# A change to a kernel

A Trainium2 kernel in raw Bass. Each change is traced through the code before it is run; then its result is given, and at the end why.

## The inputs

From the reference program:

~~~python
kernel_name = 'mk_flamingo_gated_d1_seqx_r2_8cf811'
~~~

The reference program's inputs, by name, type and shape:

~~~text
x: float32 [2, 2048, 512]
ctx_1024: float32 [2, 77, 512]
mask_BxS_ff1: float32 [2, 2048]
mask_BxS2_ik0: int32 [2, 77]
g_xattn: float32 [1]
g_ffn: float32 [1]
L0_xattn_Ws: float32 [512, 512]
L0_xattn_W: float32 [512, 512]
L0_xattn_w: float32 [512, 1]
L0_xattn_b: float32 [1, 512]
L0_xattn_Wcw: float32 [1, 512]
L0_xattn_bcw: float32 [1]
L0_xattn_Wcb: float32 [1, 512]
L0_xattn_bcb: float32 [1]
L0_ffn_clip_x: float32 [1]
L0_ffn_clip_down: float32 [1]
L0_ffn_w_gate: float32 [1408, 512]
L0_ffn_w_up: float32 [1408, 512]
L0_ffn_w_down: float32 [512, 1408]
~~~

## The kernel

This version passes the check below. Parts that the changes do not touch are left out, as marked.

~~~python
import math
import concourse.bass as bass
from concourse import mybir
from contextlib import ExitStack
def flamingo_gated_block(nc, x, ctx_in, q_mask, g_xattn, g_ffn, Ws, W, w, b, Wcw, bcw, Wcb, bcb,
                         clip_x, clip_down, w_gate, w_up, w_down, out, h_spill):
    f32 = mybir.dt.float32
    bf16 = mybir.dt.bfloat16
    i32 = mybir.dt.int32
    i16 = mybir.dt.int16
    ALU = mybir.AluOpType
    ACT = mybir.ActivationFunctionType
    AX = mybir.AxisListType.X
    B, S, D = x.shape
    T = ctx_in.shape[1]
    I = w_gate.shape[0]
    P = 128
    TILES = B * S // P
    BT = S // P
    EC = D // P
    IC = I // P
    RB = B * S // 512
    BTL = 4
    SLOTS = 6
    SPILLED = RB - SLOTS
    NEG = -1e30
    PAD = -3e38
    EPS = 1e-5
    QMAX = 127.0
    MAGIC = 12582912.0
    XSLOT = 7
    STAGE = EC * T
    PER_B, PIECES = STAGE, 2 * STAGE
    SLOT, NSLOT = 3 * S, 3
    EARLY, FIRST = 9, 6
    PHASES = B * EC
    GROUPS = (3, 4, 4, 4, 4, 4, 4, 4)
    MASK_STEPS = 1 + PHASES + sum(len(set(GROUPS[ph:ph + EC])) for ph in range(0, PHASES, EC))
    LIMIT = 10.5
    NG = sum(GROUPS)
    GMAX = max(GROUPS)
    GROUP0 = [sum(GROUPS[:ph]) for ph in range(PHASES + 1)]
    T0 = 4 * GROUPS[0]
    PHASE_OF = [ph for ph in range(PHASES) for _ in range(GROUPS[ph])]
    POOLED = [g + 1 < NG and PHASE_OF[g] // EC == PHASE_OF[g + 1] // EC for g in range(NG)]
    POOLED_TO = [sum(POOLED[:g]) for g in range(NG + 1)]
    TAILS_TO = [g - POOLED_TO[g] for g in range(NG + 1)]
    KG = -(-T // 32)
    Q4 = 4
    assert S == Q4 * 512 and B == 2 and D == Q4 * P and T <= 32 * KG
    x_rows = x.rearrange("b s d -> (b s) d")
    out_rows = out.rearrange("b s d -> (b s) d")
    x_tiles = x_rows.rearrange("(t p) d -> p t d", p=P)
    stack = ExitStack()
    with stack:
        def sb(name, shape, dt=f32):
            return stack.enter_context(nc.sbuf_tensor(name, shape, dt))
        def sem(name):
            return stack.enter_context(nc.semaphore(name))
# ... lines 60 to 64 left out
        poly = [ring[:, k * S:(k + 1) * S] for k in (3, 4)]
# ... lines 66 to 80 left out
        FIT = EC * I // D
        def x_first(i):
            return early[:, i * D:(i + 1) * D] if i < FIT else late[:, (i - FIT) * D:(i - FIT + 1) * D]
        aux = sb("aux", [P, 7680])
# ... lines 85 to 90 left out
        prods = [aux[:, at:at + 2 * Q4 * KG * 32].rearrange("p (c t n) -> p c t n", c=2, t=Q4) for at in (6272, 4096)]
        sd_bc = aux[:, 4096:4608].rearrange("p (k c) -> p k c", k=EC)
        xqT = aux[:, 0:2048].bitcast(bf16).rearrange("p (s k r) -> p s k r", s=2, k=EC)
        xt = aux[:, 2048:3584].rearrange("p (s c) -> p s c", s=3)
        xu = aux[:, 3584:4096].bitcast(i16).rearrange("p (s c) -> p s c", s=2)
        xres = [aux[:, c:c + D] for c in (3072, 2048, 2560, 0, 512, 1024, 1536)]
        x1 = aux[:, 3584:5632].rearrange("p (s c) -> p s c", s=4)
        sg = aux[:, 4608:5632].rearrange("p (s c) -> p s c", s=2)
        xq = aux[:, 5632:6144].bitcast(bf16).rearrange("p (s c) -> p s c", s=2)
        y = aux[:, 5632:7168].rearrange("p (s c) -> p s c", s=3)
        scol = aux[:, 7168:7680]
        E_HOME = [ring[:, 8 * S:9 * S], late[:, 0:S]] * 2 + [ring[:, 8 * S:9 * S], aux[:, 2048:4096]] * 2
        coef = aux[:, 7040:7040 + PHASES * 4 * GMAX].rearrange("p (s m g) -> p s m g", s=PHASES, m=4)
        wterm = aux[:, 7168:7168 + PHASES * 16 * GMAX].rearrange("p (s m g i) -> p s m g i", s=PHASES, m=4, g=GMAX)
        ident = sb("ident", [P, P])
        identb = sb("identb", [P, P], bf16)
        bcast = sb("bcast", [P, P])
        atxt = sb("atxt", [P, EC, B * T])
        crow = sb("crow", [P, 2, B, KG * 32])
        wslide = sb("wslide", [P, EC, 63])
        ctab = sb("ctab", [P, EC, B, 4 * GMAX])
        cpair = sb("cpair", [P, 2, EC, GMAX, 2])
        XPAD = 4 * GMAX - 4
        xflat = sb("xflat", [P, 8 * (XPAD + 32)])
# ... lines 115 to 149 left out
        sd = sb("sd", [P, EC])
        hm = xflat[:, 96:96 + RB * IC]
        ps = stack.enter_context(nc.psum_tensor("ps", [P, 8 * 512], f32))
        def bank(k):
            return ps[:, k * 512:(k + 1) * 512]
        def bankb(k):
            return bank(k).bitcast(bf16)
        TB, FB, WB, AB, SOFTB = (3, 4), (5, 6), (7, 4), (2, 7, 7, 7), ((3, 4, 3, 4), (3, 4, 5, 6))
# ... lines 158 to 164 left out
        wq_ready = sem("wq_ready")
# ... lines 166 to 187 left out
        scored = sem("scored")
# ... lines 189 to 200 left out
        ctab_ready = sem("ctab_ready")
        table_step = sem("table_step")
        coef_ready = sem("coef_ready")
        slide_ready = sem("slide_ready")
        e_raw = sem("e_raw")
        e_ready = sem("e_ready")
        poly_step = sem("poly_step")
        recip_ready = sem("recip_ready")
        lead_ready = sem("lead_ready")
        tail_ready = sem("tail_ready")
        pooled_ready = sem("pooled_ready")
        first_done = sem("first_done")
        prod_ready = sem("prod_ready")
        tanh_done = sem("tanh_done")
        shifted = sem("shifted")
        exp_done = sem("exp_done")
        soft_done = sem("soft_done")
        ws_ready = sem("ws_ready")
        xq_ready = sem("xq_ready")
        xq_transposed = sem("xq_transposed")
        up_done = sem("up_done")
        xqT_ready = sem("xqT_ready")
        xqT_in = sem("xqT_in")
# ... lines 224 to 243 left out
        wq_transposed = sem("wq_transposed")
        wq_copied = sem("wq_copied")
        mstd_step = sem("mstd_step")
        sd_spread = sem("sd_spread")
# ... lines 248 to 256 left out
        NC = len(cuts)
        def later(at):
            return at + 3
        BEHIND = 12
        def slot(a):
            return ring[:, a % 3 * S:(a % 3 + 1) * S]
        def slot_free(a):
            return ACT_AT[a - 3] + 1 if a >= 3 else a + 1
        MAX0_AT = {14 + 2 * i: i for i in range(BT)}
        TEXT_AT = {10 + 6 * (e - 1): e for e in range(1, EC)}
        BIAS_AT = {later(at): e for at, e in TEXT_AT.items()}
        CTAB_AT = 34
        CROW_AT, MASK_AT = 27, 10
        STATS_AT = {84 + 4 * i: i for i in range(BT)}
        CHAIN_AT = {148 + 2 * k: k for k in range(2)}
        NORM_AT = {172 + 6 * i: i for i in range(BT)}
        MAX1_AT = {at + 2: i for at, i in NORM_AT.items()}
        TRANS_AT = {at + BEHIND: i for at, i in NORM_AT.items()}
        COPY_AT = {later(at): i for at, i in TRANS_AT.items()}
        FEATS, FEAT_AT = [], {}
        for ph in range(B * EC):
# ... lines 278 to 283 left out
        def feats_for(ph):
            return sum(bt * EC + e <= ph for bt, e, part, _, _ in FEATS)
        JOBS = [("gu", i) for i in range(IC)] + [("d", i) for i in range(EC)]
        NJOB = len(JOBS)
        JOB_AT = (50, 66, 100, 268, 290, 390, 406, 422, 438, 454, 470, 486, 502, 518, 532)
        QUANT_AT = {at + k: (job, k) for job, at in enumerate(JOB_AT) for k in range(4)}
        WT_AT = {at + 3 + BEHIND + h: (job, h) for job, at in enumerate(JOB_AT) for h in range(2)}
        WCOPY_AT = {later(at + 4 + BEHIND): job for job, at in enumerate(JOB_AT)}
        WT_BYTES = [16 if kind == "d" else 32 for kind, _ in JOBS]
        RHO_AT = {PER_B + k: (0, k) for k in range(KG)}
        TSCORE_AT = {PER_B + at: (0, c) for c, at in enumerate((18, 22, 50, 56))}
        SHIFT_AT = {PER_B + at: (0, c) for c, at in enumerate((22, 27, 54, 60))}
        EXP_AT = {at + BEHIND + 4: f for at, f in SHIFT_AT.items()}
        SUMS_AT = {PER_B + at: (0, c) for c, at in enumerate((46, 52, 78, 84))}
        MSTD_AT, SD_AT, SCOL_AT = 520, 545, PIECES - 10
        EXP_E_AT = {13: 0}
        for ph in range(1, PHASES):
            fed = max(at for at, (n, k) in FEAT_AT.items() if n == feats_for(ph) - 1)
            EXP_E_AT[later(fed) + 8] = ph
        EXP_P = {ph: p for p, ph in EXP_E_AT.items()}
        def make_plan():
            step, exp_e, clamp = 1.9, 1.9, 1.25
            poly, recip, prod, pooled = 8.35, 12.87, 2.25, 4.65
            lag, clock, free, pool_free = 2.5, 0.0, 8.0, 0.0
            acts, terms, ops, ends, starts = [], [], [], [], []
            for ph in range(PHASES):
                bt = ph // EC
                starts.append(clock)
                clock += exp_e
                for t in range(4 * GROUPS[ph], T):
                    if len(acts) >= EARLY:
                        clock += step
                    acts.append((bt, clock, ("act", ph, t)))
                if ph % EC == EC - 1:
                    ends.append(clock)
            starts.append(clock)
            def when(p):
                ph, skip = p // T, EARLY if p < T else 0
                return starts[ph] + (starts[ph + 1] - starts[ph]) * (p % T - skip) / (T - skip)
# ... lines 323 to 326 left out
            def run(cost):
                nonlocal free
                while chores and chores[0][0] <= free:
                    free += chores.pop(0)[1]
                at, free = free, free + cost
                return at
# ... lines 333 to 364 left out
            def key(at):
                return next((p for p, late_at in enumerate(times) if late_at >= at), len(times) - 1)
            return [what for _, _, what in items], [(key(at), k, g) for at, k, g in ops]
        PLAN, X_OPS = make_plan()
        assert len(PLAN) == PIECES and all(k[0] == "act" for k in PLAN[:EARLY])
        ACT_NO, POS, FIRST_ACT, ACTS_TO = {}, {}, {}, [0] * (PHASES + 1)
        OPENS = {}
# ... lines 372 to 383 left out
        ACT_AT = {a: p for p, a in ACT_NO.items()}
        NACT = len(ACT_NO)
        assert all(p < POS[g, 0 if k in ("poly", "recip") else k] for p, k, g in X_OPS)
        FEAT_COPY_AT = {}
        for at, (f, k) in FEAT_AT.items():
            if k == EC - 1:
                ph = FEATS[f][0] * EC + FEATS[f][1]
                FEAT_COPY_AT.setdefault(max(later(at), FIRST_ACT.get(ph - 1, 0) + 2), []).append((f, ph))
        def tails_done(eng, g):
            if POOLED[g]:
                eng.wait_ge(pooled_ready, 2 * POOLED_TO[g + 1])
            else:
                eng.wait_ge(tail_ready, 2 * TAILS_TO[g + 1])
        def store_out(sp, n):
            rb, j = order2[n // 4], n % 4
            sp.wait_ge(y_ready, n + 1)
            sp.dma_start(out_rows[(4 * rb + j) * P:(4 * rb + j + 1) * P, :], y[:, n % 3, :])\
              .then_inc(out_stored[n % 3], 16)
        def tail_products(c):
            e3 = e_sb[:, c, :].rearrange("p (r t) -> p r t", r=Q4)
            return prods[c % 2], e3, crow[:, :, 1, :]
        @block.sync
        def _(sp):
            def x_pair(g):
                for i in (2 * g, 2 * g + 1):
                    sp.dma_start(x_first(i), x_rows[i * P:(i + 1) * P, :]).then_inc(x_in[g], 16)
            x_pair(0)
            x_pair(1)
            sp.dma_start(w_sb[:, :, 0:P], W.rearrange("(k p) e -> p k e", p=P)[:, :, 0:P]).then_inc(w_in[0], 16)
            sp.dma_start(ws_sb[:, :, 0:P], Ws.rearrange("(k p) e -> p k e", p=P)[:, :, 0:P]).then_inc(ws_in[0], 16)
            for g in range(2, BT // 2):
# ... lines 415 to 417 left out
            def x_again(n):
                i = n % BT
                sp.dma_start(xs[:, i % 4, :], x_rows[(BT + i) * P:(BT + i + 1) * P, :]).then_inc(xs_in[i % 4], 16)
            def weight_in(job):
                kind, row = JOBS[job]
                if kind == "d":
                    sp.dma_start(wstage[:, :], w_down[row * P:(row + 1) * P, :]).then_inc(wt_in, 16)
                else:
                    sp.dma_start(wstage[:, 0:D], w_gate[row * P:(row + 1) * P, :]).then_inc(wt_in, 16)
                    sp.dma_start(wstage[:, D:2 * D], w_up[row * P:(row + 1) * P, :]).then_inc(wt_in, 16)
# ... lines 428 to 432 left out
            for p in range(PIECES):
# ... lines 434 to 442 left out
                if p in QUANT_AT and QUANT_AT[p][1] == 3 and QUANT_AT[p][0] + 1 < NJOB:
                    sp.wait_ge(wq_ready, QUANT_AT[p][0] + 1)
                    weight_in(QUANT_AT[p][0] + 1)
            sp.wait_ge(max_ready, BT)
            sp.wait_ge(xn_transposed, TILES)
            sp.wait_ge(pooled_ready, 2 * POOLED_TO[NG])
            sp.wait_ge(tail_ready, 2 * TAILS_TO[NG])
            def transpose_in(n):
                rb, j = n // 4, n % 4
                sp.wait_ge(xq_ready, n + 1)
                if n > 4:
                    sp.wait_ge(xqT_in, 16 * (n - 4))
                if rb >= 2 and j == 0:
                    sp.wait_ge(up_done, IC * (rb - 1))
                sp.dma_start_transpose(xqT[:, rb % 2, :, j * P:(j + 1) * P], xq[:, n % 2, :]).then_inc(xqT_in, 16)
# ... lines 458 to 470 left out
            def residual_in(n):
                rb, j = order2[n // 4], n % 4
                if n < 3:
                    sp.wait_ge(xu_ready, TILES - 2 + n)
                elif n < XSLOT:
                    sp.wait_ge(up_done, IC * (RB - 1 if n < 5 else RB))
                else:
                    sp.wait_ge(x1_ready, n - XSLOT + 1)
                sp.dma_start(xres[n % XSLOT], x_rows[(4 * rb + j) * P:(4 * rb + j + 1) * P, :])\
                  .then_inc(xr_in[n % XSLOT], 16)
            AHEAD = 4
# ... lines 482 to 502 left out
        def _(pool):
            nc.gpsimd.memset(ident[:, :], 0.0).then_inc(pool_step, 1)
            nc.gpsimd.memset(wslide[:, :, :], 0.0).then_inc(pool_step, 1)
            pool.wait_ge(pool_step, 2)
            nc.gpsimd.affine_select(out=ident[:, :], in_=ident[:, :], compare_op=ALU.not_equal, fill=1.0,
                                    base=0, pattern=[[-1, P]], channel_multiplier=1).then_inc(pool_step, 1)
            pool.wait_ge(pool_step, 3)
            nc.gpsimd.tensor_copy(identb[:, :], ident[:, :]).then_inc(consts_ready, 1)
            nc.gpsimd.memset(crow[:, :, :, :], 0.0).then_inc(consts_ready, 1)
            nc.gpsimd.memset(bcast[:, :], 1.0).then_inc(consts_one, 1)
            nc.gpsimd.memset(xslide, 0.0).then_inc(consts_one, 1)
            pool.wait_ge(cols_ready, 1)
            nc.gpsimd.tensor_copy(wslide[:, :, 31:32], wcol.unsqueeze(2)).then_inc(wslide_ready, 1)
            nc.gpsimd.tensor_scalar(wneg[:, :], wcol, -2.0, None, ALU.mult).then_inc(table_step, 1)
            nc.gpsimd.tensor_copy(wcb_bc, cwcol.unsqueeze(3).to_broadcast([P, 2, EC, P])).then_inc(wc_spread, 1)
            for c, src in enumerate((g_xattn, g_ffn, clip_x, clip_down, bcw, bcb)):
                pool.dma_start(scal[:, c:c + 1], src.partition_broadcast(P)).then_inc(scal_in, 16)
            for part in range(Q4):
                for k in range(KG):
# ... lines 522 to 525 left out
            def clamp_text(e):
                pool.wait_ge(atxt_ready, e + 1)
                nc.gpsimd.tensor_scalar(ctab[:, e, :, :],
                                        atxt[:, e, :].rearrange("p (b t) -> p b t", b=B)[:, :, 0:4 * GMAX],
                                        -LIMIT, LIMIT, ALU.max, ALU.min).then_inc(text_clamped, 1)
            def tables(bt, e0, e1):
                n, ph0 = e1 - e0, EC * bt + e0
                def tt(out, a, b, op):
                    nc.gpsimd.tensor_tensor(out, a, b, op).then_inc(table_step, 1)
                    steps[0] += 1
                    pool.wait_ge(table_step, steps[0])
                pool.wait_ge(ctab_ready, 1 if e1 == 1 else 2)
                ones = bcast[:, 0:n * GMAX].rearrange("p (e g) -> p e g", e=n)
                c = ctab[:, e0:e1, bt, :].rearrange("p e (g q i) -> p e g q i", q=2, i=2)
                w = wterm[:, ph0:ph0 + n, :, :, :].rearrange("p e m g (q i) -> p e m g q i", q=2)
                sm, pr, co = cpair[:, 0, 0:n, :, :], cpair[:, 1, 0:n, :, :], coef[:, ph0:ph0 + n, :, :]
                for q in range(2):
                    tt(sm[:, :, :, q], c[:, :, :, q, 0], c[:, :, :, q, 1], ALU.add)
                    tt(pr[:, :, :, q], c[:, :, :, q, 0], c[:, :, :, q, 1], ALU.mult)
                tt(co[:, :, 3, :], sm[:, :, :, 0], sm[:, :, :, 1], ALU.add)
                tt(co[:, :, 0, :], pr[:, :, :, 0], pr[:, :, :, 1], ALU.mult)
                tt(co[:, :, 2, :], sm[:, :, :, 0], sm[:, :, :, 1], ALU.mult)
                tt(co[:, :, 2, :], co[:, :, 2, :], pr[:, :, :, 0], ALU.add)
                tt(co[:, :, 2, :], co[:, :, 2, :], pr[:, :, :, 1], ALU.add)
                tt(w[:, :, 0, :, 0, 0], pr[:, :, :, 0], sm[:, :, :, 1], ALU.mult)
                tt(w[:, :, 0, :, 1, 0], pr[:, :, :, 1], sm[:, :, :, 0], ALU.mult)
                tt(co[:, :, 1, :], w[:, :, 0, :, 0, 0], w[:, :, 0, :, 1, 0], ALU.add)
                for q in range(2):
                    for i in range(2):
                        tt(w[:, :, 1, :, q, i], c[:, :, :, q, i], pr[:, :, :, 1 - q], ALU.mult)
                        tt(w[:, :, 2, :, q, i], c[:, :, :, q, i], sm[:, :, :, 1 - q], ALU.mult)
                        tt(w[:, :, 2, :, q, i], w[:, :, 2, :, q, i], pr[:, :, :, q], ALU.add)
                        tt(w[:, :, 1, :, q, i], w[:, :, 1, :, q, i], w[:, :, 0, :, q, 0], ALU.add)
                        tt(w[:, :, 3, :, q, i], c[:, :, :, q, i], ones, ALU.mult)
                for q in range(2):
                    for i in range(2):
                        tt(w[:, :, 0, :, q, i], co[:, :, 0, :], ones, ALU.mult)
                for e in range(e0, e1):
                    row = wterm[:, EC * bt + e, :, :, :]
                    nc.gpsimd.tensor_scalar(row, row, wneg[:, e:e + 1], None, ALU.mult).then_inc(coef_ready, 1)
            def slide(g):
                ph = PHASE_OF[g]
                pool.wait_ge(coef_ready, ph + 1)
                if g >= 2:
                    pool.wait_ge(scored, POS[g - 2, 3] + 1)
                nc.gpsimd.tensor_copy(xslide[:, g % 2, :, XPAD:XPAD + 4], wterm[:, ph, :, g - GROUP0[ph], :])\
                  .then_inc(slide_ready, 1)
            def pooled_terms(g):
                ph = PHASE_OF[g]
                e = E_HOME[ph]
                pool.wait_ge(lead_ready, g + 1)
                if g:
                    pool.wait_ge(scored, POS[g - 1, 3] + 1)
                pool.wait_ge(poly_step, 4 * (g + 1) + 4)
                nc.gpsimd.tensor_tensor(terms[1], terms[0], e, ALU.mult).then_inc(pooled_ready, 1)
                pool.wait_ge(pooled_ready, 2 * POOLED_TO[g] + 1)
                nc.gpsimd.tensor_tensor(terms[2], terms[1], e, ALU.mult).then_inc(pooled_ready, 1)
            clamp_text(0)
            pool.wait_ge(consts_one, 2)
            tables(0, 0, 1)
            slide(0)
            slide(1)
            for e in range(1, EC):
                clamp_text(e)
            for g in range(NG):
                if POOLED[g]:
                    pooled_terms(g)
                if g == 0:
                    tables(0, 1, EC)
                if g == 1:
                    tables(1, 0, EC)
                if g + 2 < NG:
                    slide(g + 2)
            pool.wait_ge(scol_ready, 1)
            for c in range(Q4):
                products, e3, cr = tail_products(c)
                pool.wait_ge(exp_done, Q4 + c + 1)
                if c >= 2:
                    pool.wait_ge(soft_step, 3 * Q4 + c - 1)
                nc.gpsimd.tensor_tensor(products, e3.unsqueeze(1).to_broadcast([P, 2, Q4, KG * 32]),
                                        cr.unsqueeze(2).to_broadcast([P, 2, Q4, KG * 32]), ALU.mult)\
                  .then_inc(prod_ready, 1)
        @block.scalar
        def _(act):
# ... lines 610 to 615 left out
            def copy_first(i):
                act.wait_ge(xn_transposed, i + 1)
                nc.scalar.activation(xnT[:, :, i * P:(i + 1) * P], bank(TB[i % 2]).rearrange("p (k c) -> p k c", k=EC),
                                     ACT.Identity).then_inc(xnT_ready, 1)
            def copy_feat_first(part):
                act.wait_ge(projected, part + 1)
                nc.scalar.activation(feat[:, 0, part * 512:(part + 1) * 512], bank(FB[part % 2]), ACT.Identity)\
                  .then_inc(feat_ready, 1)
            def c_table(e0, e1):
                act.wait_ge(text_clamped, e1)
                nc.scalar.activation(ctab[:, e0:e1, :, :], ctab[:, e0:e1, :, :], ACT.Exp, scale=-2.0)\
                  .then_inc(ctab_ready, 1)
            def early_tanh(part, t0, t1):
                act.wait_ge(feat_ready, part + 1)
                act.wait_ge(atxt_ready, 1)
                cols = slice(part * 512, (part + 1) * 512)
                for t in range(t0, t1):
                    last = nc.scalar.activation(ring[:, t * S + part * 512:t * S + part * 512 + 512], feat[:, 0, cols], ACT.Tanh, bias=atxt[:, 0, T0 + t:T0 + t + 1])
                    if part == Q4 - 1:
                        last.then_inc(early_done, 1)
# ... lines 636 to 665 left out
            def exp_scores(bt, c):
                act.wait_ge(shifted, Q4 * bt + c + 1)
                es = e_sb[:, c, :]
                nc.scalar.activation(es, es, ACT.Exp).then_inc(exp_done, 1)
            def exp_e(ph):
                act.wait_ge(feat_ready, feats_for(ph))
                if ph == 0:
                    act.wait_ge(scored, EARLY)
                if ph == 1:
                    act.wait_ge(first_done, 1)
# ... lines 676 to 682 left out
            for p in range(EARLY, PIECES):
# ... lines 684 to 689 left out
                if p in ACT_NO:
                    _, ph, t = PLAN[p]
                    a, bt, e = ACT_NO[p], ph // EC, ph % EC
                    if p == FIRST_ACT[ph]:
                        act.wait_ge(feat_ready, feats_for(ph))
                        act.wait_ge(atxt_ready, e + 1)
                    act.wait_ge(scored, slot_free(a))
                    nc.scalar.activation(slot(a), feat[:, ph % 2, :], ACT.Tanh,
                                         bias=atxt[:, e, bt * T + t:bt * T + t + 1]).then_inc(tanh_done, 1)
            act.wait_ge(masks_step, MASK_STEPS)
            act.wait_ge(scored, PIECES)
            nc.scalar.activation(rho_sb[:, 1, :], bank(1), ACT.Identity, bias=negm[:, 1, 1:2]).then_inc(rho_copied, 1)
            for c in range(Q4):
# ... lines 703 to 710 left out
            def scale_x(n):
                act.wait_ge(xt_in[n % 3], 16 * (n // 3 + 1))
                if n >= 2:
                    act.wait_ge(xq_ready, n - 1)
                nc.scalar.activation(xu[:, n % 2, :], xt[:, n % 3, :], ACT.Identity, bias=beta[:, n:n + 1],
                                     scale=alpha[:, n:n + 1]).then_inc(xu_ready, 1)
            def copy_xqT(n):
                rb, j = n // 4, n % 4
                act.wait_ge(xq_transposed, n + 1)
                nc.scalar.activation(xqT[:, rb % 2, :, j * P:(j + 1) * P],
                                     bankb(6 + n % 2)[:, 0:D].rearrange("p (k c) -> p k c", k=EC),
                                     ACT.Identity).then_inc(xqT_ready, 1)
# ... lines 723 to 740 left out
            def scale_h(q, j):
                if q >= SLOTS and j == 0:
                    act.wait_ge(h_loaded[q - SLOTS], 16 * NC)
                part = h_slots[:, slot2[q], :, j * P:(j + 1) * P]
                nc.scalar.activation(h_int[:, slot2[q], :, j, 0:P], part, ACT.Copy, scale=gmax[:, 3:4]).then_inc(hu_ready, 1)
            def residual(n):
                rb, j = order2[n // 4], n % 4
                g = 4 * rb + j
                act.wait_ge(xr_in[n % XSLOT], 16 * (n // XSLOT + 1))
                if n >= 4:
                    act.wait_ge(y_ready, n - 3)
                nc.scalar.activation(x1[:, n % 4, :], xres[n % XSLOT], ACT.Identity, bias=resB[:, g:g + 1],
                                     scale=resA[:, g:g + 1]).then_inc(x1_ready, 1)
# ... lines 754 to 761 left out
        def _(dve):
            steps = [0]
            def link(ins):
                steps[0] += 1
                ins.then_inc(dve_step, 1)
                dve.wait_ge(dve_step, steps[0])
            v = nc.vector
            def move(dst, src):
                return v.tensor_scalar(dst, src, 1.0, None, ALU.mult)
            def chained(lead, ops):
                for k, op in enumerate(ops):
                    if lead + k:
                        dve.wait_ge(dve_chain, lead + k)
                    ins = op()
                    ins.then_inc(dve_chain, 1)
            def rsqrt_ops(o, a, t, q):
                return [lambda: v.tensor_scalar(o.bitcast(i32), a.bitcast(i32), -0.5, float(0x5f3759df),
                                                ALU.mult, ALU.add),
                        lambda: v.tensor_tensor(t, o, o, ALU.mult),
                        lambda: v.tensor_tensor(t, t, a, ALU.mult),
                        lambda: v.scalar_tensor_tensor(q, t, -10.0 / 3.0, t, ALU.add, ALU.mult),
                        lambda: v.scalar_tensor_tensor(o, q, 5.0, o, ALU.add, ALU.mult),
                        lambda: v.tensor_tensor(t, o, o, ALU.mult),
                        lambda: v.scalar_tensor_tensor(t, t, -0.5 * 0.375 ** 3, a, ALU.mult, ALU.mult),
                        lambda: v.scalar_tensor_tensor(o, t, 1.5 * 0.375, o, ALU.add, ALU.mult)]
            def mean_rstd_ops(s):
                st, mn, rs = bn[:, s, :], mean[:, s], rstd[:, s]
                a, c, q = ta[:, s], tb[:, s], var[:, s]
                return [lambda: v.tensor_tensor(mn, st[:, :, 1], st[:, :, 4], ALU.add),
                        lambda: v.tensor_scalar(mn, mn, 0.5, None, ALU.mult),
                        lambda: v.tensor_tensor(a, st[:, :, 1], st[:, :, 4], ALU.subtract),
                        lambda: v.scalar_tensor_tensor(a, a, 0.25, a, ALU.mult, ALU.mult),
                        lambda: v.scalar_tensor_tensor(c, st[:, :, 2], D * EPS, st[:, :, 5], ALU.add, ALU.add),
                        lambda: v.scalar_tensor_tensor(c, c, 1.0 / D, a, ALU.mult, ALU.add)] + rsqrt_ops(rs, c, a, q)
            STAT = 6 + 8
            def stats_of(src, i):
                v.bn_stats(bn[:, i, :], src).then_inc(stats_ready, 1)
            def block_stats(first, n, turn):
                dve.wait_ge(stats_ready, first + n)
                chained(STAT * turn, mean_rstd_ops(slice(first, first + n)))
            def normalise(buf, i, turn):
                dve.wait_ge(dve_chain, STAT * (turn + 1))
                v.tensor_scalar(buf, buf, mean[:, i:i + 1], rstd[:, i:i + 1], ALU.subtract, ALU.mult)\
                 .then_inc(xn_ready, 1)
            def row_max(buf, i):
                dve.wait_ge(xn_ready, i + 1)
                return v.tensor_reduce(mxn[:, i:i + 1], buf, AX, ALU.max, apply_absolute_value=True)
# ... lines 809 to 814 left out
            def first_stats(g0, g1, turn):
                for g in range(g0, g1):
                    dve.wait_ge(x_in[g], 32)
                    for i in (2 * g, 2 * g + 1):
                        stats_of(x_first(i), i)
                block_stats(2 * g0, 2 * (g1 - g0), turn)
                for i in range(2 * g0, 2 * g1):
                    normalise(x_first(i), i, turn)
            def text_bias(e):
                dve.wait_ge(txt_projected, e + 1)
                v.tensor_scalar(atxt[:, e, :], bank(AB[e])[:, 0:B * T],
                                bcol[:, e:e + 1], None, ALU.add).then_inc(atxt_ready, 1)
            first_stats(0, 2, 0)
            first_stats(2, 4, 1)
# ... lines 829 to 835 left out
            def half_sum(half):
                rows = slice(half * S // 2, (half + 1) * S // 2)
                for t in range(FIRST, EARLY):
                    v.tensor_scalar(ring[:, t * S:(t + 1) * S][:, rows], feat[:, 0, rows], atxt[:, 0, T0 + t:T0 + t + 1], None,
                                    ALU.add).then_inc(half_sums, 1)
# ... lines 841 to 848 left out
            def masks():
# ... lines 850 to 857 left out
                for ph, size in enumerate(GROUPS):
# ... lines 859 to 869 left out
                    for part in range(Q4):
                        rows = slice(32 * part, 32 * part + 4 * size)
                        shifted_mask = negm[rows, 0, ph // EC:ph // EC + 1]
                        last = v.tensor_scalar(shifted_mask, shifted_mask, wsum_to[rows, ph:ph + 1], None, ALU.add)
                    last.then_inc(masks_step, 1)
                    n += 1
                    dve.wait_ge(masks_step, n)
            dve.wait_ge(consts_ready, 2)
            def x_poly(g):
                ph = PHASE_OF[g]
                j = g - GROUP0[ph]
                e, d = E_HOME[ph], poly[g % 2]
                if g == GROUP0[ph]:
                    dve.wait_ge(e_raw, ph + 1)
                    v.tensor_scalar(e, e, math.exp(-2 * LIMIT), math.exp(2 * LIMIT), ALU.max, ALU.min).then_inc(e_ready, 1)
                dve.wait_ge(e_ready, ph + 1)
                dve.wait_ge(coef_ready, ph + 1)
                if g >= 2:
                    dve.wait_ge(scored, POS[g - 2, 0] + 1)
                co = [coef[:, ph, m, j:j + 1] for m in range(4)]
                v.scalar_tensor_tensor(d, e, co[3], e, ALU.add, ALU.mult).then_inc(poly_step, 1)
                for k in (2, 1):
                    dve.wait_ge(poly_step, 4 * g + 3 - k)
                    v.scalar_tensor_tensor(d, d, co[k], e, ALU.add, ALU.mult).then_inc(poly_step, 1)
                dve.wait_ge(poly_step, 4 * g + 3)
                v.tensor_scalar(d, d, co[0], None, ALU.add).then_inc(poly_step, 1)
            def x_recip(g):
                d = poly[g % 2]
                dve.wait_ge(poly_step, 4 * g + 4)
                v.reciprocal(d, d).then_inc(recip_ready, 1)
            def x_term(g, m):
                ph = PHASE_OF[g]
                e = E_HOME[ph]
                if g:
                    dve.wait_ge(scored, POS[g - 1, m] + 1)
                if m == 1:
                    dve.wait_ge(recip_ready, g + 1)
                    if g:
                        tails_done(dve, g - 1)
                    v.tensor_tensor(terms[0], poly[g % 2], e, ALU.mult).then_inc(lead_ready, 1)
                else:
                    if m == 2:
                        dve.wait_ge(lead_ready, g + 1)
                    else:
                        dve.wait_ge(tail_ready, 2 * TAILS_TO[g] + 1)
                    v.tensor_tensor(terms[m - 1], terms[m - 2], e, ALU.mult).then_inc(tail_ready, 1)
            def copy_xnT(i):
                dve.wait_ge(xn_transposed, BT + i + 1)
                dve.wait_ge(projected, Q4 * EC)
                v.tensor_copy(xnT[:, :, i * P:(i + 1) * P], bank(TB[i % 2]).rearrange("p (k c) -> p k c", k=EC))\
                 .then_inc(xnT_ready, 1)
            def copy_feat(n):
                _, _, _, home, col = FEATS[n]
                dve.wait_ge(projected, n + 1)
                move(feat[:, home, col:col + 512], bank(FB[n % 2])).then_inc(feat_ready, 1)
            def soft_rho(bt, k):
                dve.wait_ge(scored, PER_B * (bt + 1))
                v.tensor_scalar(rho_sb[:, k, :], bank(k), negm[:, k, bt:bt + 1], None, ALU.add).then_inc(rho_copied, 1)
            def by_tile(t):
                return t.rearrange("p (k r g) -> p r k g", k=KG, r=Q4)
            def soft_shift(bt, c):
                n = Q4 * bt + c
                dve.wait_ge(rho_transposed, n + 1)
                scores = by_tile(bank(SOFTB[bt][c])[:, 0:KG * P])
                v.tensor_reduce(smx[:, c, :], scores, mybir.AxisListType.XY, ALU.max).then_inc(smx_ready, 1)
                dve.wait_ge(smx_ready, n + 1)
                v.tensor_tensor(e_sb[:, c, :].rearrange("p (r k g) -> p r k g", r=Q4, k=KG), scores,
                                smx[:, c, :].unsqueeze(2).unsqueeze(3).to_broadcast([P, Q4, KG, 32]),
                                ALU.subtract).then_inc(shifted, 1)
# ... lines 939 to 952 left out
            def tail_den(c):
                _, e3, _ = tail_products(c)
                dve.wait_ge(exp_done, Q4 + c + 1)
                v.tensor_reduce(den[:, BT:TILES].rearrange("p (r c) -> p r c", c=Q4)[:, :, c], e3, AX, ALU.add)
            def tail_num(c):
                products, _, _ = tail_products(c)
                dve.wait_ge(prod_ready, c + 1)
                v.tensor_reduce(num[:, :, BT:TILES].rearrange("p n (r c) -> p n r c", c=Q4)[:, :, :, c], products, AX, ALU.add)\
                 .then_inc(soft_step, 1)
            def quantise_weights(job, step):
                kind, row = JOBS[job]
                parts, width = (1, I) if kind == "d" else (2, 2 * D)
# ... lines 965 to 967 left out
                if step == 0:
                    dve.wait_ge(wt_in, sum(WT_BYTES[:job + 1]))
                    v.tensor_reduce(wsc[:, 0:parts], whole.rearrange("p (c d) -> p c d", c=parts), AX,
                                    ALU.max, apply_absolute_value=True).then_inc(wt_step, 1)
                elif step == 1:
                    dve.wait_ge(wt_step, lead + 1)
                    v.tensor_scalar(wsc[:, 0:parts], wsc[:, 0:parts], 1.0 / QMAX, None, ALU.mult).then_inc(wt_step, 1)
                    dve.wait_ge(wt_step, lead + 2)
                    v.reciprocal(wsc[:, 2:2 + parts], wsc[:, 0:parts]).then_inc(wt_step, 1)
# ... lines 977 to 982 left out
                else:
# ... lines 984 to 988 left out
                    else:
                        move(sgu[:, row, :], wsc[:, 0:2])
                    v.tensor_scalar(wq_sb[:, 0:width], whole, MAGIC, QMAX, ALU.subtract, ALU.min).then_inc(wq_ready, 1)
            def copy_weights(job):
                kind, row = JOBS[job]
                cols = slice(row * P, (row + 1) * P)
                dve.wait_ge(wq_transposed, job + 1)
                if kind == "d":
                    tails_done(dve, GROUP0[EC] - 1)
                    move(wd[:, 0:8, cols], bankb(WB[0]).rearrange("p (j c) -> p j c", j=8))
                    move(wd[:, 8:IC, cols], bankb(WB[1])[:, 0:(IC - 8) * P]
                         .rearrange("p (j c) -> p j c", j=IC - 8)).then_inc(wq_copied, 1)
                else:
                    move(wgu8[:, :, cols], bankb(WB[0]).rearrange("p (j c) -> p j c", j=2 * EC)).then_inc(wq_copied, 1)
            for p in range(EARLY, PIECES):
# ... lines 1004 to 1049 left out
                if p == MSTD_AT:
# ... lines 1051 to 1059 left out
                     .then_inc(mstd_step, 1)
                    dve.wait_ge(mstd_step, 4)
                    v.tensor_tensor(mstd[:, :], mstd[:, :], mxn[:, :], ALU.mult)
                    dve.wait_ge(gates_ready, 1)
                    v.tensor_scalar(tgr[:, :], rstd[:, :], tg[:, 0:1], None, ALU.mult)
                    v.tensor_scalar(sig[:, :], sig[:, :], 1.0, None, ALU.add).then_inc(mstd_step, 1)
                    dve.wait_ge(mstd_step, 5)
                    v.reciprocal(sig[:, :], sig[:, :])
                if p == SD_AT:
                    v.tensor_copy(sd_bc, sd[:, :].unsqueeze(2).to_broadcast([P, EC, P])).then_inc(sd_spread, 1)
                if p == SCOL_AT:
                    dve.wait_ge(sd_transposed, 1)
                    dve.wait_ge(slide_ready, NG)
                    v.tensor_copy(scol, bank(TB[0])).then_inc(scol_ready, 1)
                for at, kind, g in X_OPS:
                    if at == p:
                        if kind == "poly":
                            x_poly(g)
                        elif kind == "recip":
                            x_recip(g)
                        else:
                            x_term(g, kind)
            def weighted_mean(first, last):
                link(v.reciprocal(den[:, first:last], den[:, first:last]))
                return v.tensor_tensor(num[:, :, first:last], num[:, :, first:last],
                                       den[:, first:last].unsqueeze(1).to_broadcast([P, 2, last - first]), ALU.mult)
            dve.wait_ge(soft_step, 3 * Q4)
            link(weighted_mean(0, BT))
            dve.wait_ge(scored, PIECES)
            for k in (0, 2):
                v.tensor_scalar(rho_sb[:, k, :], bank(k), negm[:, k, 1:2], None, ALU.add).then_inc(rho_copied, 1)
            for c in range(Q4):
                soft_shift(1, c)
# ... lines 1093 to 1123 left out
            scale_of(tb[:, :], 0, 1)
            v.tensor_scalar(ab[:, :, :], ab[:, :, :], gmax[:, 3:4], None, ALU.mult).then_inc(alpha_ready, 1)
            v.tensor_scalar(sgux[:, :, :], sgu[:, :, :], gmax[:, 2:3], None, ALU.mult).then_inc(sgux_ready, 1)
            def quantise_x(n):
                dve.wait_ge(xu_ready, n + 1)
                if 2 <= n < 6:
                    dve.wait_ge(xq_transposed, n - 1)
                if n >= 6:
                    dve.wait_ge(xqT_in, 16 * (n - 5))
                v.tensor_scalar(xq[:, n % 2, :], xu[:, n % 2, :], -QMAX - 1.0, QMAX, ALU.max, ALU.min)\
                 .then_inc(xq_ready, 1)
# ... lines 1135 to 1159 left out
            def clip_h(q, j):
                rows = slice(j * P, (j + 1) * P)
                dve.wait_ge(hu_ready, 4 * q + j + 1)
                if q >= 2:
                    dve.wait_ge(down_done, 4 * (q - 2) + j + 1)
                v.tensor_scalar(hq[:, q % 2, :, rows], h_int[:, slot2[q], :, j, 0:P], -QMAX - 1.0, QMAX,
                                ALU.max, ALU.min).then_inc(hq_ready, 1)
# ... lines 1167 to 1182 left out
        def _(pe):
            mm = nc.tensor.matmul
            def transpose_rows(buf, i):
                pe.wait_ge(xn_ready, i + 1)
                if i >= 2:
                    pe.wait_ge(xnT_ready, i - 1)
                for k in range(EC):
                    last = nc.tensor.transpose(bank(TB[i % 2])[:, k * P:(k + 1) * P], buf[:, k * P:(k + 1) * P], ident[:, :])
                last.then_inc(xn_transposed, 1)
            def project(n, steps=range(EC)):
                bt, e, part, _, _ = FEATS[n]
                if 0 in steps:
                    pe.wait_ge(xnT_ready, BT * bt + 4 * (part + 1))
                    if n >= 2:
                        pe.wait_ge(feat_ready, n - 1)
                for k in steps:
                    last = mm(bank(FB[n % 2]), w_sb[:, k, e * P:(e + 1) * P], xnT[:, k, part * 512:(part + 1) * 512],
                              start=(k == 0), stop=(k == EC - 1), skip_group_check=True)
                if EC - 1 in steps:
                    last.then_inc(projected, 1)
            def project_text(e):
                for k in range(EC):
                    last = mm(bank(AB[e])[:, 0:B * T], ws_sb[:, k, e * P:(e + 1) * P],
                              txtT[:, k, :], start=(k == 0), stop=(k == EC - 1))
                last.then_inc(txt_projected, 1)
            def keep_warm(n, to=WB[0]):
                for _ in range(n):
                    mm(bank(to)[:, 0:P], identb[:, :], identb[:, :], start=True, stop=True)
# ... lines 1211 to 1247 left out
            def score(p):
# ... lines 1249 to 1258 left out
                else:
# ... lines 1260 to 1262 left out
                    if m == 1:
                        pe.wait_ge(lead_ready, n + 1)
                    elif m and POOLED[n]:
                        pe.wait_ge(pooled_ready, 2 * POOLED_TO[n] + m - 1)
# ... lines 1267 to 1276 left out
                for part in range(Q4):
                    last = mm(bank(k)[32 * part:32 * part + 32, :], rows, piece[:, part * 512:(part + 1) * 512],
                              start=opens, stop=True, skip_group_check=True)
                last.then_inc(scored, 1)
            def transpose_scores(bt, c):
                if c >= 2 and bt == 0:
                    pe.wait_ge(shifted, c - 1)
                for k in range(KG):
                    last = nc.tensor.transpose(bank(SOFTB[bt][c])[:, k * P:(k + 1) * P], rho_sb[:, k, c * P:(c + 1) * P],
                                               ident[:, :])
                last.then_inc(rho_transposed, 1)
            def transpose_weights(job, half):
                kind, _ = JOBS[job]
                if half == 0:
                    pe.wait_ge(wq_ready, job + 1)
                    if job:
                        pe.wait_ge(wq_copied, job)
# ... lines 1294 to 1340 left out
            pe.wait_ge(scol_ready, 1)
            pe.wait_ge(wq_copied, NJOB)
            pe.wait_ge(feat_ready, len(FEATS))
            keep_warm(20)
# ... lines 1345 to 1351 left out
            FIRST_STEPS = 3
            def transpose_xq(n):
                pe.wait_ge(xq_ready, n + 1)
                if n >= 2:
                    pe.wait_ge(xqT_ready, n - 1)
                for k in range(EC):
                    last = nc.tensor.transpose(bankb(6 + n % 2)[:, k * P:(k + 1) * P],
                                               xq[:, n % 2, k * P:(k + 1) * P], identb[:, :])
                last.then_inc(xq_transposed, 1)
            pe.wait_ge(alpha_ready, 1)
            pe.wait_ge(wq_copied, IC + EC)
            def first_rows(t):
                pe.wait_ge(xqT_ready, t + 1)
                cols = slice(t * P, (t + 1) * P)
                for i in range(FIRST_STEPS):
                    for g in range(2):
                        for k in range(EC):
                            last = mm(bank(3 * g + i)[:, cols], wgu8[:, 2 * k + g, i * P:(i + 1) * P],
                                      xqT[:, 0, k, cols], start=(k == 0), stop=(k == EC - 1))
                        if t == BTL - 1:
                            last.then_inc(up_done if g else gate_done, 1)
# ... lines 1373 to 1407 left out
_INS = ['x', 'ctx_1024', 'mask_BxS2_ik0', 'g_xattn', 'g_ffn', 'L0_xattn_Ws', 'L0_xattn_W', 'L0_xattn_w',
        'L0_xattn_b', 'L0_xattn_Wcw', 'L0_xattn_bcw', 'L0_xattn_Wcb', 'L0_xattn_bcb', 'L0_ffn_clip_x',
        'L0_ffn_clip_down', 'L0_ffn_w_gate', 'L0_ffn_w_up', 'L0_ffn_w_down']
def kernel(**inputs):
# ... lines 1412 to 1417 left out
    for name in _INS:
        a = _np.ascontiguousarray(inputs[name])
        arrays[f"in_{name}_dram"] = a
        args.append(nc.dram_tensor(f"in_{name}_dram", a.shape, _mybir.dt.from_np(a.dtype), kind="ExternalInput").ap())
    shape = arrays["in_x_dram"].shape
    out = nc.dram_tensor("out_0_dram", shape, _mybir.dt.float32, kind="ExternalOutput").ap()
    ffn = arrays["in_L0_ffn_w_gate_dram"].shape[0]
    spill = nc.dram_tensor("hidden_spill", (2, 128, ffn // 128, 512), _mybir.dt.float32, kind="Internal").ap()
# ... lines 1426 to 1429 left out
~~~

## The check

Each version is built for the chip and then run in the instruction-level simulator with its race detector on. The run must end, and the outputs must be finite and agree with the reference within bounds. A version can fail by a data race, a semaphore race, a deadlock, NaN or inf, wrong values, a read of memory that it has not written, or a refusal by the build. The simulator fills memory that was never written with NaN and refuses most reads of bytes that still belong to an earlier tile.

## Change 1, to the kernel above

~~~diff
--- before.py
+++ after.py
@@ -45,6 +45,8 @@
     POOLED = [g + 1 < NG and PHASE_OF[g] // EC == PHASE_OF[g + 1] // EC for g in range(NG)]
     POOLED_TO = [sum(POOLED[:g]) for g in range(NG + 1)]
     TAILS_TO = [g - POOLED_TO[g] for g in range(NG + 1)]
+    OPENER = [g == GROUP0[PHASE_OF[g]] for g in range(NG)]
+    OPENERS_TO = [sum(OPENER[:g]) for g in range(NG + 1)]
     KG = -(-T // 32)
     Q4 = 4
     assert S == Q4 * 512 and B == 2 and D == Q4 * P and T <= 32 * KG
@@ -100,7 +102,6 @@
         y = aux[:, 5632:7168].rearrange("p (s c) -> p s c", s=3)
         scol = aux[:, 7168:7680]
         E_HOME = [ring[:, 8 * S:9 * S], late[:, 0:S]] * 2 + [ring[:, 8 * S:9 * S], aux[:, 2048:4096]] * 2
-        coef = aux[:, 7040:7040 + PHASES * 4 * GMAX].rearrange("p (s m g) -> p s m g", s=PHASES, m=4)
         wterm = aux[:, 7168:7168 + PHASES * 16 * GMAX].rearrange("p (s m g i) -> p s m g i", s=PHASES, m=4, g=GMAX)
         ident = sb("ident", [P, P])
         identb = sb("identb", [P, P], bf16)
@@ -211,6 +212,8 @@
         pooled_ready = sem("pooled_ready")
         first_done = sem("first_done")
         prod_ready = sem("prod_ready")
+        base_ready = sem("base_ready")
+        base_first = sem("base_first")
         tanh_done = sem("tanh_done")
         shifted = sem("shifted")
         exp_done = sem("exp_done")
@@ -302,8 +305,8 @@
             EXP_E_AT[later(fed) + 8] = ph
         EXP_P = {ph: p for p, ph in EXP_E_AT.items()}
         def make_plan():
-            step, exp_e, clamp = 1.9, 1.9, 1.25
-            poly, recip, prod, pooled = 8.35, 12.87, 2.25, 4.65
+            step, exp_e, clamp = 1.9, 1.9, 2.45
+            poly, recip, prod, pooled = 7.1, 12.87, 2.25, 4.65
             lag, clock, free, pool_free = 2.5, 0.0, 8.0, 0.0
             acts, terms, ops, ends, starts = [], [], [], [], []
             for ph in range(PHASES):
@@ -402,6 +405,10 @@
         def tail_products(c):
             e3 = e_sb[:, c, :].rearrange("p (r t) -> p r t", r=Q4)
             return prods[c % 2], e3, crow[:, :, 1, :]
+        def c_of(g, i):
+            ph = PHASE_OF[g]
+            t = 4 * (g - GROUP0[ph]) + i
+            return ctab[:, ph % EC, ph // EC, t:t + 1]
         @block.sync
         def _(sp):
             def x_pair(g):
@@ -538,18 +545,12 @@
                 ones = bcast[:, 0:n * GMAX].rearrange("p (e g) -> p e g", e=n)
                 c = ctab[:, e0:e1, bt, :].rearrange("p e (g q i) -> p e g q i", q=2, i=2)
                 w = wterm[:, ph0:ph0 + n, :, :, :].rearrange("p e m g (q i) -> p e m g q i", q=2)
-                sm, pr, co = cpair[:, 0, 0:n, :, :], cpair[:, 1, 0:n, :, :], coef[:, ph0:ph0 + n, :, :]
+                sm, pr = cpair[:, 0, 0:n, :, :], cpair[:, 1, 0:n, :, :]
                 for q in range(2):
                     tt(sm[:, :, :, q], c[:, :, :, q, 0], c[:, :, :, q, 1], ALU.add)
                     tt(pr[:, :, :, q], c[:, :, :, q, 0], c[:, :, :, q, 1], ALU.mult)
-                tt(co[:, :, 3, :], sm[:, :, :, 0], sm[:, :, :, 1], ALU.add)
-                tt(co[:, :, 0, :], pr[:, :, :, 0], pr[:, :, :, 1], ALU.mult)
-                tt(co[:, :, 2, :], sm[:, :, :, 0], sm[:, :, :, 1], ALU.mult)
-                tt(co[:, :, 2, :], co[:, :, 2, :], pr[:, :, :, 0], ALU.add)
-                tt(co[:, :, 2, :], co[:, :, 2, :], pr[:, :, :, 1], ALU.add)
                 tt(w[:, :, 0, :, 0, 0], pr[:, :, :, 0], sm[:, :, :, 1], ALU.mult)
                 tt(w[:, :, 0, :, 1, 0], pr[:, :, :, 1], sm[:, :, :, 0], ALU.mult)
-                tt(co[:, :, 1, :], w[:, :, 0, :, 0, 0], w[:, :, 0, :, 1, 0], ALU.add)
                 for q in range(2):
                     for i in range(2):
                         tt(w[:, :, 1, :, q, i], c[:, :, :, q, i], pr[:, :, :, 1 - q], ALU.mult)
@@ -559,7 +560,7 @@
                         tt(w[:, :, 3, :, q, i], c[:, :, :, q, i], ones, ALU.mult)
                 for q in range(2):
                     for i in range(2):
-                        tt(w[:, :, 0, :, q, i], co[:, :, 0, :], ones, ALU.mult)
+                        tt(w[:, :, 0, :, q, i], pr[:, :, :, 0], pr[:, :, :, 1], ALU.mult)
                 for e in range(e0, e1):
                     row = wterm[:, EC * bt + e, :, :, :]
                     nc.gpsimd.tensor_scalar(row, row, wneg[:, e:e + 1], None, ALU.mult).then_inc(coef_ready, 1)
@@ -576,10 +577,20 @@
                 pool.wait_ge(lead_ready, g + 1)
                 if g:
                     pool.wait_ge(scored, POS[g - 1, 3] + 1)
-                pool.wait_ge(poly_step, 4 * (g + 1) + 4)
+                pool.wait_ge(poly_step, 3 * (g + 2))
                 nc.gpsimd.tensor_tensor(terms[1], terms[0], e, ALU.mult).then_inc(pooled_ready, 1)
                 pool.wait_ge(pooled_ready, 2 * POOLED_TO[g] + 1)
                 nc.gpsimd.tensor_tensor(terms[2], terms[1], e, ALU.mult).then_inc(pooled_ready, 1)
+            def base(g):
+                ph = PHASE_OF[g]
+                pool.wait_ge(ctab_ready, 1 if ph == 0 else 2)
+                pool.wait_ge(e_ready, ph + 1)
+                pool.wait_ge(poly_step, 3 * g)
+                if g >= 2:
+                    pool.wait_ge(lead_ready, g - 1)
+                    tails_done(pool, g - 2)
+                    pool.wait_ge(scored, POS[g - 2, 0] + 1)
+                nc.gpsimd.tensor_scalar(poly[g % 2], E_HOME[ph], c_of(g, 1), None, ALU.add).then_inc(base_ready, 1)
             clamp_text(0)
             pool.wait_ge(consts_one, 2)
             tables(0, 0, 1)
@@ -588,8 +599,12 @@
             for e in range(1, EC):
                 clamp_text(e)
             for g in range(NG):
+                if g == 0:
+                    base(1)
                 if POOLED[g]:
                     pooled_terms(g)
+                if g + 2 < NG and not OPENER[g + 2]:
+                    base(g + 2)
                 if g == 0:
                     tables(0, 1, EC)
                 if g == 1:
@@ -877,25 +892,26 @@
             dve.wait_ge(consts_ready, 2)
             def x_poly(g):
                 ph = PHASE_OF[g]
-                j = g - GROUP0[ph]
                 e, d = E_HOME[ph], poly[g % 2]
                 if g == GROUP0[ph]:
                     dve.wait_ge(e_raw, ph + 1)
                     v.tensor_scalar(e, e, math.exp(-2 * LIMIT), math.exp(2 * LIMIT), ALU.max, ALU.min).then_inc(e_ready, 1)
                 dve.wait_ge(e_ready, ph + 1)
-                dve.wait_ge(coef_ready, ph + 1)
-                if g >= 2:
-                    dve.wait_ge(scored, POS[g - 2, 0] + 1)
-                co = [coef[:, ph, m, j:j + 1] for m in range(4)]
-                v.scalar_tensor_tensor(d, e, co[3], e, ALU.add, ALU.mult).then_inc(poly_step, 1)
-                for k in (2, 1):
-                    dve.wait_ge(poly_step, 4 * g + 3 - k)
-                    v.scalar_tensor_tensor(d, d, co[k], e, ALU.add, ALU.mult).then_inc(poly_step, 1)
-                dve.wait_ge(poly_step, 4 * g + 3)
-                v.tensor_scalar(d, d, co[0], None, ALU.add).then_inc(poly_step, 1)
+                dve.wait_ge(ctab_ready, 1 if ph == 0 else 2)
+                if OPENER[g]:
+                    if g >= 2:
+                        dve.wait_ge(scored, POS[g - 2, 0] + 1)
+                    v.tensor_scalar(d, e, c_of(g, 1), None, ALU.add).then_inc(base_first, 1)
+                    dve.wait_ge(base_first, OPENERS_TO[g] + 1)
+                else:
+                    dve.wait_ge(base_ready, g + 1 - OPENERS_TO[g])
+                for n, i in enumerate((0, 2, 3)):
+                    if n:
+                        dve.wait_ge(poly_step, 3 * g + n)
+                    v.scalar_tensor_tensor(d, e, c_of(g, i), d, ALU.add, ALU.mult).then_inc(poly_step, 1)
             def x_recip(g):
                 d = poly[g % 2]
-                dve.wait_ge(poly_step, 4 * g + 4)
+                dve.wait_ge(poly_step, 3 * g + 3)
                 v.reciprocal(d, d).then_inc(recip_ready, 1)
             def x_term(g, m):
                 ph = PHASE_OF[g]
@@ -1066,6 +1082,7 @@
                     dve.wait_ge(mstd_step, 5)
                     v.reciprocal(sig[:, :], sig[:, :])
                 if p == SD_AT:
+                    dve.wait_ge(wq_ready, NJOB)
                     v.tensor_copy(sd_bc, sd[:, :].unsqueeze(2).to_broadcast([P, EC, P])).then_inc(sd_spread, 1)
                 if p == SCOL_AT:
                     dve.wait_ge(sd_transposed, 1)
~~~

### Trace

1. Hunks in order.
- `OPENER`, `OPENERS_TO`: new compile-time lists.
- `coef` (aux 7040:7168) is dropped.
- Semaphores `base_ready` and `base_first` are added.
- `make_plan` costs: clamp 1.25 to 2.45, poly 8.35 to 7.1.
- `c_of(g, i)` gives a [P,1] column of `ctab`.
- `tables` loses every write to `co`; `w[:, :, 0, ...]` is now filled from `pr` times `pr`.
- `pooled_terms` waits `poly_step` at 3*(g+2) instead of 4*(g+1)+4.
- New Pool function `base(g)` writes `poly[g % 2]`; its calls go into the Pool loop.
- `x_poly` becomes one starter plus three products, three `poly_step` increments per group; `coef_ready` is no longer waited on there. `x_recip` waits 3*g+3.
- At `SD_AT`, a wait on `wq_ready` at NJOB is added.

2. Does the arithmetic agree? The old chain gave (((e+co3)e+co2)e+co1)e+co0, with coefficients that are the symmetric sums of four c values. The new chain starts at e+c1, then `scalar_tensor_tensor(d, e, c_of(g, i), d, ALU.add, ALU.mult)` gives (e+c)·d for i = 0, 2, 3. Both equal the product of the four (e+c_i). Range: e and c lie within exp(±21), so the largest product is 16·exp(84), about 4.9e37, below 3.4e38; the smallest stays above 1e-37 or so. The reciprocal is about 2e-38 at worst, still a normal number. No overflow.

3. Does `c_of` select the right column? Old j was g-GROUP0[ph], and `c` split 4*GMAX columns as (g q i), so group j owns columns 4j..4j+3. New t = 4*j+i matches. GROUP0 is 0, 3, 7, 11, 15, 19, 23, 27, 31. For g=0: columns 0..3. For g=17: ph=4, j=2, e=0, bt=1, columns 8..11. For g=30: ph=7, j=3, columns 12..15, inside 16. The index order [e, bt] matches `[P, EC, B, 4*GMAX]`.

4. Is anything in `tables` left reading a dropped value? `w[...,0,:,0,0]` and `w[...,0,:,1,0]` are still written before row 1 adds them. After that, row 0 gets `pr[..., 0] * pr[..., 1]`, which is what co[0] held. `cpair` is still intact, since nothing rewrites `pr` in between. Operand shapes are [P,n,GMAX] on all three sides. `tt` counts `steps` itself, so fewer instructions shift no printed constant; every printed `table_step` wait in it uses `steps[0]`. The sole remaining coefficient user would be `x_poly`, and it has been rewritten.

5. `base_ready` counts. Calls: base(1), then at loop g=0 base(2); g=1 skips 3 (opener); g=2 base(4); base(5), base(6); 7 is skipped; at g=14 base(16); last, at g=28, base(30). The consumer for g=1 waits 2-1=1; g=2 waits 3-1=2; g=4 waits 5-2=3; g=16 waits 17-5=12 (sixteen groups 1..16 minus openers 3, 7, 11, 15 is 12); g=30 waits 31-8=23. All agree. `base_first` for g=0 is 1, g=3 is 2, g=27 is 8: agreed. Each has one producing engine.

6. `poly_step` counts. Group g raises it from 3g to 3g+3. In-group waits are 3g+1 and 3g+2, so each product sees its predecessor completed, as needed since the Trainium skill's VectorE page warns that DRAIN does not make a same-engine read-after-write safe. The opener start is guarded by `base_first`, the other start by `base_ready`. `x_recip` waits 3g+3, and `pooled_terms(g)` waits 3(g+2), poly g+1 finished, as before. The unseen lines of `score` print no `poly_step` wait; they cannot be judged.

7. Could Pool overwrite `poly[g % 2]` too early? Readers of group g-2: recip, x_term(g-2, 1) and the score of piece 0. `lead_ready` at g-1 covers the first two, `scored` at POS[g-2,0]+1 the third. For base(1), no such waits apply, and `poly[1]` is ring slot 4, an early tanh slot. exp_e(0) has `act.wait_ge(scored, EARLY)`; the clamp waits `e_raw`, and base(1) waits `e_ready` 1. The nine early pieces, slot 4's among them, are therefore all read. `poly[0]` in x_poly(0) is covered by the same chain.

8. Is E_HOME safe under the new Pool read? base waits `e_ready` ph+1, so it sees the clamped value. For base(4), e_ready 2 comes from x_poly(3), and `poly_step` 12 demands it as well. For most phases the later exp_e(ph+2) overwrites the home; part of its waits are left out. However, base(g) precedes poly(g), recip and the lead term, so any wait that protects the final term read also covers base.

9. Can the new waits cycle? Trip g=0: base(1) needs poly(0), which needs e_raw 1, e_ready 1 and ctab_ready 1. Trip g=2: pooled_terms(2) needs poly(3), an opener, so no base; its ctab_ready 2 comes from text clamps issued before this loop. base(4) then follows. Trip g=14: POOLED[14] is false, so base(16) waits `tail_ready` 2*TAILS_TO[15]=2, from x_term(14, 2) and (14, 3) on VectorE. If those sat behind x_poly(16), there would be a cycle. x_term(15, 1) already waits `tails_done(dve, 14)`, so they precede that term; its position against x_poly(16) lies in the omitted part of `make_plan`. No printed line gives a cycle.

10. Changed costs move X_OPS. The assert `p < POS[...]` guards part of this; the scheduling body is left out, so nothing further follows.

11. What did the removed `coef_ready` wait also order? VectorE later writes `scol` over `wterm`, but `dve.wait_ge(slide_ready, NG)` stands before it. `ctab` is not rewritten after its Exp in printed lines, and `x_poly` waits `ctab_ready` 1 for ph 0 and 2 later, matching c_table's two increments.

12. `SD_AT` wait: JOB 14 starts at 532, its step 3 is at 535, below 545, and it increments `wq_ready` to 15 = NJOB (IC 11 plus EC 4). The wait is on work already issued by the same engine, so it returns, and it orders the `sd` writes before the copy.

13. Legality: Pool `tensor_scalar` takes SBUF fp32 tensors and a [P,1] SBUF fp32 scalar, no PSUM. VectorE's inputs all start at partition 0. Dropping `coef` frees space inside `aux`. Two more semaphores are a small growth.

14. The riskiest new access is the Pool write of `poly[g % 2]` while VectorE, TensorE and Pool share the rotation; `lead_ready` g-1 and `scored` POS[g-2,0]+1 close it. Residual risk sits in the omitted plan order, as a hang. The forecast is that the version passes.

Verdict before the run: it passes the check (chance of passing: 84 in 100).

### Result

The version passed the check. It also gave the right result on a Trainium2 chip.

## Why change 1 passed

A near version failed with a data race:

~~~text
RaceCondition: Single-core race (core 0)
READ(sd) without proper synchronization with prior op WRITE(sd) which is DVE instruction #560, but this READ is only synchronized with DVE instructions through #559.
Prior Instruction I-4041 : DVE TensorScalarPtr wait:S[wq_transposed]>=14 out=[dt.float32@sd_set+3:[[4, 128], [1, 1]]] in=[dt.float32@wsc_set:[[4, 128], [1, 1]], 1] op0=AluOpType.mult reverse0=False op1=AluOpType.bypass reverse1=False apply_transpose=False is_tensor_scalar_addr=False is_scalar_tensor_tensor=False is_tensor_tensor_scan=False negate_second_output=False 
[cut]
~~~

From that version to this one:

~~~diff
--- before.py
+++ after.py
@@ -589,4 +589,5 @@
                 if g >= 2:
                     pool.wait_ge(lead_ready, g - 1)
+                    tails_done(pool, g - 2)
                     pool.wait_ge(scored, POS[g - 2, 0] + 1)
                 nc.gpsimd.tensor_scalar(poly[g % 2], E_HOME[ph], c_of(g, 1), None, ALU.add).then_inc(base_ready, 1)
@@ -1082,4 +1083,5 @@
                     v.reciprocal(sig[:, :], sig[:, :])
                 if p == SD_AT:
+                    dve.wait_ge(wq_ready, NJOB)
                     v.tensor_copy(sd_bc, sd[:, :].unsqueeze(2).to_broadcast([P, EC, P])).then_inc(sd_spread, 1)
                 if p == SCOL_AT:
~~~

The easiest place to break is the same-engine read of `sd` at `SD_AT`. Job 14, the last of 15 (`JOB_AT` entry 532), runs its step 3 at 535. The copy `v.tensor_copy(sd_bc, sd[:, :]...)` follows at 545, only in program order.

The near version lacks `dve.wait_ge(wq_ready, NJOB)`. Its message names WRITE(sd) as DVE instruction #560, column `sd_set+3`, a product from `wsc_set`, while the READ is synchronised only through #559. The printed code does not show that write, but column 3 fits the fourth "d" job, which is job 14.

With the line, the copy waits for 15 `wq_ready` increments. The fifteenth sits on the `wq_sb` instruction that ends step 3, likely after the `sd` write on the same strict-FIFO engine. The rule is in the message and in the Trainium skill's VectorE page: program order and the DRAIN do not make a same-engine read-after-write safe; a semaphore wait does.

The passing kernel before the change has the same copy without this wait. What protected it is likely a VectorE wait on a later `poly_step` or similar increment from an `X_OPS` item placed between 535 and 545. The new costs and fewer self-waits may have moved or removed it; the plan body is left out, so this is not shown.

The trace in hindsight. Step 12 decided the case: step 3 at 535, copy at 545, fifteen increments, and a wait that returns and orders the `sd` writes. It rested on a left-out `sd` write, which the message now confirms for column 3. Step 14 ranked the `poly[g % 2]` rotation as riskiest, whereas the near run broke on `sd`. Steps 5, 6 and 9 recount correctly, including 12 for g=16, 23 for g=30 and `TAILS_TO[15]` = 1. Steps 8, 9 and 10 left doubts on omitted `exp_e` waits and plan order; the pass settles that the simulator meets no hang or race there, and the chip run gave the right result. Neither shows which omitted line closes them.

To carry over. When a change alters a static schedule's costs or removes self-waits on VectorE, list each later VectorE read that relied on a passing-by wait, and check that it waits on an increment carried by its producer or by a later compute instruction of VectorE, or that an explicit drain stands between the two.
